# Low-rank causal rotary attention followed by a mixture-of-experts feed-forward layer

A Trainium2 kernel in raw Bass, and a series of changes to it. Each change is traced through the code, then its result is given.

The kernel runs 16 batches as a software pipeline in which every engine walks the same turns, the compute engines in 16 steps each, and semaphores alone order the engines. For each head, `head_scores` puts key-by-query scores into one of the two banks of `ST_PS`; two extra rows of `QK` carry the negative row maximum. The scalar engine writes the Exp of columns 0 to 3 * P into one of four `prob` slots, and gpsimd zeroes the entries whose key lies after the query in the first and third block with `affine_select` and increments `s_masked`. `head_values` then multiplies `prob` by `vpad`, which holds each head's values with a block of ones, so `PV_PS` collects numerators and denominators over a group of eight heads. After the last batch the same banks serve the expert layers, chunk by chunk.

## The inputs

The reference program's inputs, by name, type and shape:

~~~text
L0_attn_x: float32 [16, 256, 128]
L0_attn_W_kv: float32 [128, 32]
L0_attn_g_kv: float32 [32]
L0_attn_W_kdec: float32 [32, 128]
L0_attn_W_vdec: float32 [32, 128]
L0_attn_W_q: float32 [128, 64]
L0_attn_W_qdec: float32 [64, 128]
L0_attn_W_krope: float32 [128, 512]
L0_attn_W_qrope: float32 [64, 512]
L0_attn_W_o: float32 [128, 128]
L0_ffn_Wg: float32 [128, 8]
L0_ffn_W1: float32 [8, 128, 512]
L0_ffn_b1: float32 [8, 512]
L0_ffn_W2: float32 [8, 512, 128]
L0_ffn_b2: float32 [8, 128]
L0_ffn_Ws1: float32 [128, 512]
L0_ffn_bs1: float32 [512]
L0_ffn_Ws2: float32 [512, 128]
L0_ffn_bs2: float32 [128]
~~~

## The kernel

This version passes the check below. Parts that the changes do not touch are left out, as marked.

~~~python
from contextlib import ExitStack
import concourse.bass as bass
from concourse import mybir
F32 = mybir.dt.float32
F32R = mybir.dt.float32r
BF16 = mybir.dt.bfloat16
ALU = mybir.AluOpType
ACT = mybir.ActivationFunctionType
AX = mybir.AxisListType
P = 128
B, T, C = 16, 256, 128
NT = T // P
TILES = B * NT
H, DC, DR = 16, 8, 32
D = DC + DR
HD = H * DC
RKV, RQ = 32, 64
E, F = 8, 512
FC = F // P
NE = E + 1
SCALE = float(D) ** -0.5
NEG = -1.0e30
KQ = 3 * D
KK = KQ + 2
GH = H // 2
GW = GH * DC
SMW = RKV + RQ + E
DIAG = P + DC
LN_EPS, RMS_EPS, TOP_EPS = 1e-5, 1e-6, 1e-9
SMALL_STEPS, ROT_STEPS = 13, 2 * (4 + 2)
INIT = 1 + NT * 2 + NT + 5
STEPS = H
SHIFT = 3
PV_LAG = 2
UNITS_AT = {
# ... lines 36 to 42 left out
UNITS = [u for s in sorted(UNITS_AT) for u in UNITS_AT[s]]
MT_STEP = 1
PROJ_AT = {1: ("q", 0), 3: ("q", 1), 5: ("k", 0), 7: ("k", 1)}
ROT_AT = {2: ("q", 0), 4: ("q", 1), 6: ("k", 0), 8: ("k", 1)}
HIGH_AT = {3: ("q", 0), 5: ("q", 1), 6: ("k", 0), 9: ("k", 1)}
XN_STEP, NORM_STEP, XT_STEP, SM_STEP, QK_STEP = 8, 6, 9, 11, 15
BY_DVE = (("t", 0, "q", 0), ("t", 0, "q", 4), ("t", 1, "k", 4), ("t", 1, "q", 4))
INV_STEP = 8
WO_STEP = 9
B_UNITS = len(UNITS) + 1
B_FREES = len(UNITS) // 2
PROJ_UNITS = 4 * NT
def units_until(what):
    return UNITS.index(what) + 1
def by_dve(what):
    return what in BY_DVE
def order_of(side, j):
    return list(PROJ_AT.values()).index((side, j))
def bank_of(what):
    return units_until(what) % 2
def uses_until(what, bank):
    return (units_until(what) + bank) // 2
def at_least(eng, sem, value):
    if isinstance(value, int) and value <= 0:
        return
    eng.wait_ge(sem, value)
def known(b, last=B - 1):
    return not isinstance(b, int) or 0 <= b <= last
class Chain:
    def __init__(self, eng, sem, b, per_batch):
        self.eng, self.sem, self.b, self.per, self.n = eng, sem, b, per_batch, 0
    def add(self, ins):
        self.n += 1
        ins.then_inc(self.sem, 1)
        return self.n
    def need(self, n=None):
        self.eng.wait_ge(self.sem, self.b * self.per + (self.n if n is None else n))
def build(nc, x, W_kv, g_kv, W_kdec, W_vdec, W_q, W_qdec, W_krope, W_qrope, W_o,
# ... lines 81 to 83 left out
    parts_d = nc.dram_tensor("xn_parts", (P, 2, B * T), F32R).ap()
    with ExitStack() as ctx:
        def sb(name, shape, dt):
            return ctx.enter_context(nc.sbuf_tensor(name, shape, dt))
        def sem(name):
            return ctx.enter_context(nc.semaphore(name))
        xres = sb("xres", [P, TILES, C], F32)
        lg = sb("lg", [P, TILES, E], F32)
        with ExitStack() as raw:
            w2 = raw.enter_context(nc.sbuf_tensor("w2", [P, NE, FC, C], F32))
            w1raw = raw.enter_context(nc.sbuf_tensor("w1raw", [P, E, F], F32))
# ... lines 95 to 103 left out
        wkv = sb("wkv", [3 * RKV, 2 * HD], F32R)
        ident = sb("ident", [P, P], F32)
        identr = sb("identr", [P, P], F32R)
        identb = sb("identb", [P, P], BF16)
        mask_qk = sb("mask_qk", [P, P], BF16)
        cosx = sb("cosx", [P, NT, D], F32)
        sins = sb("sins", [P, NT, DR], F32)
        QK = sb("QK", [P, 2, 2, H, T], F32R)
        stk = {(s, j): sb(f"stk_{s}{j}", [P, H, KQ if s == "q" else KK], F32R)
               for s in "qk" for j in range(NT)}
        vpad = sb("vpad", [P, NT * H * P + P], F32)
        vraw = sb("vraw", [P, 2, NT, HD], F32)
        prob = sb("prob", [P, 4, 3 * P], F32)
        r = {s: sb(f"rot_{s}", [P, H, D], F32) for s in "qk"}
        t2 = sb("t2", [P, H, DR], F32)
        st6 = sb("st6", [P, NT, 6], F32)
        mv = sb("mv", [P, NT, 2], F32)
        rstd = sb("rstd", [P, NT], F32)
        mhalf = sb("mhalf", [P, NT], F32)
        unit = sb("unit", [P, H], F32)
        pace = sb("pace", [P, 1], F32)
        pace_pool = sb("pace_pool", [P, 1], F32)
        xn = sb("xn", [P, NT, C], F32)
        xhl = sb("xhl", [P, 2, 2, T], F32R)
        smt = sb("smt", [P, NT, SMW], F32)
        sq = sb("sq", [P, NT, RKV], F32)
        ss = sb("ss", [P, NT], F32)
        rs = sb("rs", [P, NT], F32)
        qs = sb("qs", [P, NT, 2, RQ], F32R)
        ks = sb("ks", [P, NT, 3, RKV], F32R)
        qsT = sb("qsT", [2 * RQ, NT, P], F32R)
        ksT = sb("ksT", [3 * RKV, NT, P], F32R)
        mx = sb("mx", [P, 3, H], F32)
        nhl = sb("nhl", [P, NT, 2, H], F32R)
        mT = sb("mT", [2 * H, T], F32R)
        numden = sb("numden", [P, 2, T], F32)
        num, den = numden[:, 0, :], numden[:, 1, :]
        oT = sb("oT", [P, T], F32)
        cw = sb("cw", [P, TILES, NE], F32)
        rsm = sb("rsm", [P, 3, TILES], F32)
        raw_kr = r["q"][:, :, :].rearrange("p h d -> p (h d)")[:, 0:H * DR]
        raw_qr = r["k"][:, :, :].rearrange("p h d -> p (h d)")[:, 0:H * DR]
        raw_sm = t2[:, :, :].rearrange("p h d -> p (h d)")[:, 0:SMW]
# ... lines 147 to 150 left out
        braw = numden[0:NE * FC, 0, 0:P]
        w1p = QK[:, 0, :, :, :].rearrange("p a h t -> p a (h t)")[:, :, 0:E * F]
        tile512 = lambda n: vpad[:, n * 4 * P:(n + 1) * 4 * P]
        act = [tile512(c) for c in range(FC)]
        w_rep = [tile512(FC + n) for n in range(2)]
        y_w, y_sum = tile512(FC + 2), tile512(FC + 3)
        aparts = QK[:, 1, :, :, :].rearrange("p a h t -> p (a h t)")[:, 0:2 * 2 * FC * 4 * P]\
            .rearrange("p (n a c t) -> p n a c t", n=2, a=2, c=FC)
        xc = [stk["q", n][:, :, :].rearrange("p h k -> p (h k)")[:, 0:2 * 4 * P]
# ... lines 160 to 173 left out
        banks = [ctx.enter_context(nc.psum_tensor(f"bank{i}", [P, 512], F32)) for i in range(8)]
        B_PS, ST_PS, PV_PS = banks[2:4], banks[4:6], banks[6:8]
        def diagonal(start):
            return vpad[:, start:start + GH * DIAG].rearrange("p (h c) -> p h c", c=DIAG)[:, :, 0:DC]
        def w1_part(e, part, start, n):
            return w1p[:, part, e * F + start:e * F + start + n] if e < E else ws1[:, part, start:start + n]
        def w2_part(e, part, c):
            if part:
                return w2lo[:, e, c, :]
            return w2hi[:, e, c, :] if e < E else w2hi_s[:, c, :]
        N_X = 4
        XL = TILES // N_X
# ... lines 186 to 201 left out
        s_xh = sem("xn_high_ready")
        s_xl = sem("xn_low_ready")
        s_xst = [sem(f"xn_parts{i}_stored") for i in range(2)]
        s_smh = sem("small_high_read")
        s_small = sem("small_stacks_ready")
        s_smT = sem("small_stacks_turned")
        s_afill = sem("small_bank_filled")
        s_pfill = sem("projection_bank_filled")
        s_pfree = [sem(f"projection_bank{i}_free") for i in range(2)]
        s_bfill = sem("stack_bank_filled")
        s_bfree = [sem(f"stack_bank{i}_free") for i in range(2)]
        s_rot = {s: sem(f"rotated_{s}") for s in "qk"}
        s_v = sem("values_ready")
        s_hi = {s: sem(f"high_{s}_stacked") for s in "qk"}
        s_dup = {s: sem(f"high_{s}_stacked_again") for s in "qk"}
        s_lo = {s: sem(f"low_{s}_stacked") for s in "qk"}
        s_nm = sem("negative_max_ready")
        s_mT = sem("max_rows_ready")
        s_mrow = sem("max_rows_placed")
        s_st = sem("scores_done")
        s_exp = sem("probs_ready")
        s_masked = sem("probs_masked")
        s_pv = sem("head_values_done")
        s_vp = sem("values_placed")
        s_ev = sem("group_values_read")
        s_oT = sem("attention_normed")
        s_wo = sem("attention_projected")
        s_acc = sem("attention_added")
        c_a = sem("dve_small_steps")
        c_r = sem("dve_rotation_steps")
        c_b = sem("dve_second_tile_maxima")
        c_n = sem("dve_negative_max_high")
        c_c = sem("dve_sum_inverted")
        c_s = sem("dve_setup_steps")
        s_w1h = sem("w1_high_ready")
        s_w1l = sem("w1_low_ready")
        s_ws = sem("shared_weights_loaded")
        c_rt = sem("dve_router_steps")
        s_rt = sem("router_logits_less_max")
        s_exr = sem("router_exp_ready")
        s_cw = sem("chunk_weights_ready")
        s_xc = [sem(f"xn_chunk{i}_loaded") for i in range(2)]
        s_l1 = sem("hidden_done")
# ... lines 245 to 265 left out
        CHUNKS = TILES // 4
        WA_LOADS = 4 + 5
        WM_LOADS = 7
        def run_turns(eng, body):
            for b in (-3, -2, -1, 0, 1):
                body(b, b % 2)
            with eng.Fori(1, 6) as g:
                for par in range(2):
                    body(g * 2 + par, par)
            for b in (12, 13, 14, 15, 16):
                body(b, b % 2)
        def run_chunks(eng, body):
            body(0)
            with eng.Fori(1, CHUNKS // 2) as g:
                body(g)
        def stored_before(b, par):
            return 8 * (b - par)
        def scores_of(b, s):
            return (b, s - SHIFT) if s >= SHIFT else (b - 1, s - SHIFT + H)
        def values_of(b, s):
            return (b, s - SHIFT - PV_LAG) if s >= SHIFT + PV_LAG else (b - 1, s - SHIFT - PV_LAG + H)
        @block.sync
        def _(sp):
# ... lines 289 to 293 left out
            for dst, src, n in ((raw_qr, W_qrope, 2), (raw_qd, W_qdec, 2), (raw_kv[:, 0:HD], W_kdec, 3),
                                (raw_kv[:, HD:2 * HD], W_vdec, 3), (g_rep, g_kv.rearrange("(r a) -> r a", a=1), 3)):
                rows, cols = src.shape
                sp.dma_start(dst[0:n * rows, :], src.unsqueeze(0).to_broadcast([n, rows, cols])).then_inc(s_wa, 16)
            rope_v = rope.rearrange("(j p) c -> p j c", p=P)
            sp.dma_start(cosx[:, :, :], rope_v[:, :, 0:D]).then_inc(s_wr, 16)
# ... lines 300 to 311 left out
            def turn(b, par):
                if known(b):
                    sp.wait_ge(s_mT, b + 1)
                    sp.dma_start(QK[KQ:KK, par, 0, :, :].bitcast(F32), mT[:, :].bitcast(F32)).then_inc(s_mrow, 16)
                if known(b + 3):
                    at = slice((b + 3) * T, (b + 4) * T) if isinstance(b, int) else bass.ds(sp.snap((b + 3) * T), T)
                    sp.wait_ge(s_xh, b + 4)
                    sp.wait_ge(s_xl, b + 4)
                    sp.wait_ge(s_x[0], 16)
                    sp.dma_start(parts_d[:, :, at].bitcast(F32), xhl[:, (par + 1) % 2, :, :].bitcast(F32)).then_inc(s_xst[(par + 1) % 2], 16)
# ... lines 322 to 325 left out
            def load_chunk(n, at):
                sp.dma_start(xc[n].bitcast(F32), parts_d[:, :, at].bitcast(F32)).then_inc(s_xc[n], 16)
            def store_chunk(g, n):
                at = slice((2 * g + n) * 4, (2 * g + n + 1) * 4) if isinstance(g, int) else \
                    bass.ds(sp.snap(g * 8 + 4 * n), 4)
                sp.wait_ge(s_fin, g * 2 + n + 1)
                sp.wait_ge(s_x[0], 16)
                sp.dma_start(out_d[:, at, :], xres[:, at, :]).then_inc(s_out, 16)
# ... lines 334 to 346 left out
            sp.wait_ge(s_out, 16 * CHUNKS)
        @block.gpsimd
        def _(pool):
            nc.gpsimd.memset(ident[:, :], 0.0).then_inc(s_const, 1)
            nc.gpsimd.memset(mask_qk[:, :], 0.0).then_inc(s_const, 1)
            nc.gpsimd.memset(tri8[:, :, :], 1.0).then_inc(s_const, 1)
            pool.wait_ge(s_const, 3)
            nc.gpsimd.affine_select(out=ident[:, :], in_=ident[:, :], compare_op=ALU.not_equal, fill=1.0,
                                    base=0, pattern=[[-1, P]], channel_multiplier=1).then_inc(s_const, 1)
            nc.gpsimd.affine_select(out=mask_qk[:, :], in_=mask_qk[:, :], compare_op=ALU.is_ge, fill=NEG,
                                    base=0, pattern=[[-1, P]], channel_multiplier=1).then_inc(s_const, 1)
            nc.gpsimd.affine_select(out=tri8[:, :, :], in_=tri8[:, :, :], compare_op=ALU.is_gt, fill=0.0,
                                    base=0, pattern=[[1, E], [-1, E]], channel_multiplier=0).then_inc(s_const, 1)
            nc.gpsimd.memset(vpad[:, :], 0.0).then_inc(s_init, 1)
            pool.wait_ge(s_init, 1)
            for n in range(NT * 2):
                ones = diagonal(n * GH * P + GW)
                nc.gpsimd.memset(ones, 1.0).then_inc(s_init, 1)
            for j in range(NT):
                nc.gpsimd.memset(stk["k", j][:, :, KQ:KK].bitcast(F32), 1.0).then_inc(s_init, 1)
            nc.gpsimd.memset(wsm[:, :].bitcast(F32), 0.0).then_inc(s_init, 1)
            nc.gpsimd.memset(wqb[:, :, :].bitcast(F32), 0.0).then_inc(s_init, 1)
            nc.gpsimd.memset(cw[:, :, E:NE], 0.1).then_inc(s_init, 1)
            nc.gpsimd.memset(mhalf[:, :], -0.5).then_inc(s_init, 1)
            nc.gpsimd.memset(unit[:, :], 1.0).then_inc(s_init, 1)
            pool.wait_ge(s_init, INIT)
            def place(b, g, par):
                if g == 0:
                    pool.wait_ge(s_v, NT * (b + 1))
                at_least(pool, s_pv, (b - 1) * H + (g + 1) * GH)
                for j in range(NT):
                    nc.gpsimd.tensor_tensor(
                        diagonal((j * H + g * GH) * P),
                        vraw[:, par, j, g * GW:(g + 1) * GW].rearrange("p (h d) -> p h d", d=DC),
                        unit[:, 0:GH].unsqueeze(2).to_broadcast([P, GH, DC]), ALU.mult).then_inc(s_vp, 1)
            def stack_low(b, side, j):
                low = 2 if side == "q" else 1
                pool.wait_ge(s_hi[side], b * NT + j + 1)
                nc.gpsimd.tensor_tensor(stk[side, j][:, :, low * D:(low + 1) * D], r[side][:, :, :],
                                        stk[side, j][:, :, 0:D], ALU.subtract).then_inc(s_lo[side], 1)
            def stack_again(b, side, j):
                again = 1 if side == "q" else 2
                pool.wait_ge(s_hi[side], b * NT + j + 1)
                nc.gpsimd.tensor_tensor(stk[side, j][:, :, again * D:(again + 1) * D], stk[side, j][:, :, 0:D],
                                        unit[:, :].unsqueeze(2).to_broadcast([P, H, D]), ALU.mult).then_inc(s_dup[side], 1)
            def turn(b, par):
                for s in range(STEPS):
                    bb, h = scores_of(b, s)
                    if known(bb):
                        at_least(pool, s_masked, bb * H + h)
                        pool.wait_ge(s_exp, bb * H + h + 1)
                        nc.gpsimd.tensor_tensor(pace_pool[:, :], unit[:, 0:1], unit[:, 0:1], ALU.mult)
                        blocks = prob[:, h % 4, :].rearrange("p (a q) -> p a q", a=3)[:, 0:3:2, :]
                        nc.gpsimd.affine_select(out=blocks, in_=blocks, compare_op=ALU.is_ge, fill=0.0, base=0,
                                                pattern=[[0, 2], [1, P]], channel_multiplier=-1).then_inc(s_masked, 1)
                    if known(b) and s == 0:
                        place(b, 0, par)
                    if known(b) and s == SHIFT + PV_LAG - 1:
                        place(b, 1, par)
                    if known(b + 2) and s in HIGH_AT:
                        stack_low(b + 2, *HIGH_AT[s])
                    if known(b + 2) and s - 1 in HIGH_AT:
                        stack_again(b + 2, *HIGH_AT[s - 1])
                    if known(b + 3) and s == NORM_STEP:
                        pool.wait_ge(s_var, b + 4)
                        nc.gpsimd.tensor_tensor(rstd[:, :], rstd[:, :], mhalf[:, :], ALU.pow).then_inc(s_rstd, 1)
                    if known(b + 3) and s == SM_STEP + 1:
                        pool.wait_ge(s_ms, b + 4)
                        nc.gpsimd.tensor_tensor(rs[:, :], rs[:, :], mhalf[:, :], ALU.pow).then_inc(s_rs, 1)
            run_turns(pool, turn)
            pool.wait_ge(s_bfill, B * B_UNITS)
            nc.gpsimd.memset(pick.bitcast(F32), 0.0).then_inc(s_pick, 1)
            for n in range(2):
                pool.wait_ge(s_pick, n + 1)
                nc.gpsimd.affine_select(out=pick, in_=pick.bitcast(F32), compare_op=ALU.not_equal, fill=1.0,
                                        base=-n * NE, pattern=[[-1, NE], [0, P]], channel_multiplier=1).then_inc(s_pick, 1)
        @block.scalar
        def _(sc):
            act_f = nc.scalar.activation
            sc.wait_ge(s_const, 6)
            act_f(identr[:, :], ident[:, :], ACT.Copy).then_inc(s_cast, 1)
            act_f(identb[:, :], ident[:, :], ACT.Copy).then_inc(s_cast, 1)
            def turn(b, par):
                for s in range(STEPS):
                    bb, h = scores_of(b, s)
                    if known(bb):
                        n = bb * H + h
                        sc.wait_ge(s_st, n + 1)
                        at_least(sc, s_pv, n - 3)
                        act_f(prob[:, h % 4, :], ST_PS[h % 2][:, 0:3 * P], ACT.Exp, scale=SCALE).then_inc(s_exp, 1)
                    bb, h = values_of(b, s)
                    if known(bb) and h % GH == GH - 1:
                        g = h // GH
                        rows = slice(g * GW, (g + 1) * GW)
                        sc.wait_ge(s_pv, bb * H + h + 1)
                        at_least(sc, s_oT, bb)
                        act_f(num[rows], PV_PS[g][0:GW, 0:T], ACT.Copy).then_inc(s_ev, 1)
                        act_f(den[rows], PV_PS[g][GW:2 * GW, 0:T], ACT.Copy).then_inc(s_ev, 1)
                    if isinstance(b, int) and b == -1 and s == 0:
                        sc.wait_ge(s_biasT, 1)
                        act_f(bias1[:, :], banks[1][:, 0:NE * FC], ACT.Copy).then_inc(s_bias, 1)
                    if s == MT_STEP and known(b):
                        sc.wait_ge(s_bfill, (b + 1) * B_UNITS)
                        at_least(sc, s_mrow, 16 * b)
                        act_f(mT[:, :], B_PS[0][0:2 * H, 0:T], ACT.Copy).then_inc(s_mT, 1)
                    if known(b + 1):
                        for what in UNITS_AT.get(s, ()):
                            if what[0] == "s" or by_dve(what):
                                continue
                            _, j, side, h0 = what
                            rows = KK if side == "k" else KQ
                            bank = bank_of(what)
                            sc.wait_ge(s_bfill, (b + 1) * B_UNITS + units_until(what))
                            at_least(sc, s_st, (b - 1) * H + h0 + 4)
                            act_f(QK[0:rows, (par + 1) % 2, "qk".index(side), h0:h0 + 4, j * P:(j + 1) * P],
                                  B_PS[bank][0:rows, :].rearrange("p (h t) -> p h t", h=4),
                                  ACT.Copy).then_inc(s_bfree[bank], 1)
                    if known(b + 2) and s in ROT_AT:
                        side, j = ROT_AT[s]
                        n = (b + 2) * NT + j
                        if side == "k":
                            sc.wait_ge(s_pfill, (b + 2) * PROJ_UNITS + 2 * order_of(side, j) + 1)
                            at_least(sc, s_vp, 2 * NT * (b + 1))
                            act_f(vraw[:, par, j, :], banks[0][:, HD:2 * HD], ACT.Copy).then_inc(s_v, 1)
                            at_least(sc, s_lo["k"], n)
                            act_f(r["k"][:, :, 0:DC], banks[0][:, 0:HD].rearrange("p (h d) -> p h d", h=H),
                                  ACT.Copy).then_inc(s_pfree[0], 1)
                    if known(b + 2) and s in HIGH_AT:
# ... lines 475 to 479 left out
                        at_least(sc, s_bfill, (b + 1) * B_UNITS + units_until(("t", j, side, H - 4)) if known(b + 1) else 0)
                        act_f(stk[side, j][:, :, 0:D], r[side][:, :, :], ACT.Copy).then_inc(s_hi[side], 1)
                    if known(b + 3) and s == XT_STEP:
                        sc.wait_ge(s_afill, (b + 3) * 3 + 1)
                        at_least(sc, s_xst[(par + 1) % 2], stored_before(b + 3, (par + 1) % 2))
                        at_least(sc, s_pfill, (b + 2) * PROJ_UNITS)
                        act_f(xhl[:, (par + 1) % 2, 0, :], banks[0][:, 0:T], ACT.Copy).then_inc(s_xh, 1)
                    if known(b + 3) and s == SM_STEP:
                        sc.wait_ge(s_afill, (b + 3) * 3 + 2)
# ... lines 489 to 498 left out
                    if isinstance(b, int) and b == B - 2 and s == 1:
                        sc.wait_ge(s_rt, 1)
                        act_f(pr, pr, ACT.Exp).then_inc(s_exr, 1)
                    if isinstance(b, int) and b == B - 1:
                        if 5 <= s < 5 + E:
                            e = s - 5
                            if e == 0:
                                sc.wait_ge(s_wm, 16 * WM_LOADS)
                                sc.wait_ge(s_st, (B - 1) * H)
                            act_f(w1_part(e, 0, 0, F), w1raw[:, e, :], ACT.Copy).then_inc(s_w1h, 1)
                        if 7 <= s:
                            for e in ((s - 7,) if s < STEPS - 1 else (E, )):
# ... lines 511 to 513 left out
                                else:
                                    sc.wait_ge(s_bfill, B * B_UNITS)
                                act_f(dst, w2[:, e, :, :], ACT.Copy).then_inc(s_w2h, 1)
            run_turns(sc, turn)
            def copy_spread(M, slot):
                sc.wait_ge(s_rep, M + 1)
                at_least(sc, s_yw, M - 1)
                act_f(w_rep[slot], banks[6][:, :], ACT.Copy).then_inc(s_repc, 1)
            def chunks(g):
                for n in range(2):
                    for e in range(NE):
                        m = n * NE + e
                        M = g * (2 * NE) + m
                        for c in range(FC):
                            k = e * FC + c
                            sc.wait_ge(s_l1, M * FC + c + 1)
                            at_least(sc, s_alo, (M - 1) * FC + c + 1)
                            act_f(act[c], banks[c][:, :], ACT.Silu, bias=bias1[:, k:k + 1]).then_inc(s_act[c], 1)
                            for d in ((), (0,), (1,), (2, 3))[c]:
                                if d == 0:
                                    at_least(sc, s_l2, M - 1)
                                sc.wait_ge(s_act[d], M + 1)
                                act_f(aparts[:, m % 2, 0, d, :], act[d], ACT.Copy).then_inc(s_ahi, 1)
                        if e == 0:
                            sc.wait_ge(s_cwt, g * 2 + n + 1)
                            act_f(cwT, banks[7][0:2 * NE, :], ACT.Copy).then_inc(s_cwe, 1)
                        if e > 0:
                            copy_spread(M - 1, (m - 1) % 2)
                        if isinstance(g, int) and m == 1:
                            sc.wait_ge(s_ws, 16)
                            act_f(w1_part(E, 0, 0, F), ws1raw, ACT.Copy).then_inc(s_w1h, 1)
                    copy_spread(g * (2 * NE) + (n + 1) * NE - 1, ((n + 1) * NE - 1) % 2)
            run_chunks(sc, chunks)
        @block.vector
        def _(dve):
            V = nc.vector
# ... lines 550 to 588 left out
            def normalised(b):
                i = b * NT
                dve.wait_ge(s_rstd, b + 1)
                at_least(dve, s_afill, 3 * b - 2)
                for j in range(NT):
                    at = slice(i + j, i + j + 1) if isinstance(b, int) else bass.ds(i + j, 1)
                    V.tensor_scalar(xn[:, j:j + 1, :], xres[:, at, :], mv[:, j, 0:1], rstd[:, j:j + 1],
                                    ALU.subtract, ALU.mult).then_inc(s_xn, 1)
            def small_products(b, steps):
                low = banks[1][:, :].rearrange("p (j c) -> p j c", j=NT)
# ... lines 599 to 610 left out
                steps.need()
                V.tensor_scalar(rs[:, :], ss[:, :], 1.0 / RKV, RMS_EPS, ALU.mult, ALU.add).then_inc(s_ms, 1)
            def small_stacks(b, steps):
                kv, qc = smt[:, :, 0:RKV], smt[:, :, RKV:RKV + RQ]
                dve.wait_ge(s_rs, b + 1)
                steps.add(V.tensor_tensor(kv, kv, rs[:, :].unsqueeze(2).to_broadcast([P, NT, RKV]), ALU.mult))
                steps.need()
                steps.add(V.tensor_copy(ks[:, :, 0:3:2, :], kv.unsqueeze(2).to_broadcast([P, NT, 2, RKV])))
                steps.need()
                steps.add(V.tensor_tensor(ks[:, :, 1, :], kv, ks[:, :, 0, :], ALU.subtract))
                V.tensor_tensor(qs[:, :, 1, :], qc, qs[:, :, 0, :], ALU.subtract).then_inc(s_small, 1)
            def rotate(b, side, j, steps):
# ... lines 623 to 648 left out
                V.tensor_tensor(out[:, :, DC:D], out[:, :, DC:D], t2[:, :, :], ALU.add).then_inc(s_rot[side], 1)
            def turned(ps, hs, j, steps, bank):
                hh, n = DR // 2, hs.stop - hs.start
                steps.add(V.tensor_tensor(t2[:, hs, 0:hh], ps[:, :, hh:DR],
                                          sins[:, j, 0:hh].unsqueeze(1).to_broadcast([P, n, hh]), ALU.mult))
                V.tensor_tensor(t2[:, hs, hh:DR], ps[:, :, 0:hh],
                                sins[:, j, hh:DR].unsqueeze(1).to_broadcast([P, n, hh]), ALU.mult)\
                    .then_inc(s_pfree[bank], 1)
            def place_stack(b, what, par):
                _, j, side, h0 = what
                rows = KK if side == "k" else KQ
                bank = bank_of(what)
                dve.wait_ge(s_bfill, b * B_UNITS + units_until(what))
                at_least(dve, s_st, (b - 2) * H + h0 + 4)
                V.tensor_copy(QK[0:rows, par, "qk".index(side), h0:h0 + 4, j * P:(j + 1) * P],
                              B_PS[bank][0:rows, :].rearrange("p (h t) -> p h t", h=4)).then_inc(s_bfree[bank], 1)
# ... lines 665 to 713 left out
            def turn(b, par):
                small = Chain(dve, c_a, b + 3, SMALL_STEPS)
                rot = Chain(dve, c_r, b + 2, ROT_STEPS)
                for s in range(STEPS):
                    if known(b - 1) and s == INV_STEP:
# ... lines 719 to 721 left out
                        at_least(dve, s_wo, b - 1)
                        V.tensor_tensor(oT[:, :], num, den, ALU.mult).then_inc(s_oT, 1)
                    if known(b - 1) and s == WO_STEP + 1:
                        dve.wait_ge(s_wo, b)
# ... lines 726 to 730 left out
                    if known(b + 1):
# ... lines 732 to 742 left out
                        if s == max(UNITS_AT):
# ... lines 744 to 747 left out
                            at_least(dve, s_bfill, (b + 1) * B_UNITS)
                            V.tensor_scalar(nhl[:, :, 0, :], mx[:, 0:NT, :], -1.0, None, ALU.mult).then_inc(c_n, 1)
                            dve.wait_ge(c_n, b + 2)
                            V.scalar_tensor_tensor(out=nhl[:, :, 1, :], in0=mx[:, 0:NT, :], scalar=-1.0,
                                                   in1=nhl[:, :, 0, :], op0=ALU.mult, op1=ALU.subtract).then_inc(s_nm, 1)
                    if known(b + 3):
                        if s == NORM_STEP:
# ... lines 755 to 777 left out
            def w2_low(e):
                dve.wait_ge(s_w2h, e + 1)
                high = w2hi[:, e, :, :] if e < E else w2hi_s
                V.tensor_tensor(w2lo[:, e, :, :], w2[:, e, :, :], high, ALU.subtract).then_inc(s_w2l, 1)
# ... lines 782 to 789 left out
            def add_expert(g, n, e):
                m = n * NE + e
                M = g * (2 * NE) + m
                dve.wait_ge(s_l2, M + 1)
                dve.wait_ge(s_repc, M + 1)
                at_least(dve, s_ys, M)
                V.tensor_tensor(y_w, banks[4 + m % 2][:, :], w_rep[m % 2], ALU.mult).then_inc(s_yw, 1)
                dve.wait_ge(s_yw, M + 1)
                if e == 0:
                    dve.wait_ge(s_b2, g * 2 + n + 1)
                    at_least(dve, s_tr, g * 2 + n)
                V.tensor_tensor(y_sum, y_w, banks[7][:, :] if e == 0 else y_sum, ALU.add).then_inc(s_ys, 1)
            def finish(g, n):
                chunk = slice(g * 8 + 4 * n, g * 8 + 4 * n + 4) if isinstance(g, int) else bass.ds(g * 8 + 4 * n, 4)
                dve.wait_ge(s_tr, g * 2 + n + 1)
                V.tensor_tensor(xres[:, chunk, :], banks[7][:, :].rearrange("p (i c) -> p i c", i=4),
                                xres[:, chunk, :], ALU.add).then_inc(s_fin, 1)
            def chunks(g):
                for n in range(2):
# ... lines 809 to 814 left out
                    for e in range(NE):
                        m = n * NE + e
                        M = g * (2 * NE) + m
# ... lines 818 to 825 left out
                        if e > 0:
                            add_expert(g, n, e - 1)
                        if isinstance(g, int) and m == 1:
                            dve.wait_ge(s_w1h, NE)
                            V.tensor_tensor(w1_part(E, 1, 0, F), ws1raw, w1_part(E, 0, 0, F),
                                            ALU.subtract).then_inc(s_w1l, 1)
                    add_expert(g, n, NE - 1)
            run_chunks(dve, chunks)
            finish(CHUNKS // 2 - 1, 1)
        @block.tensor
        def _(pe):
            mm = nc.tensor.matmul
            pe.wait_ge(s_const, 6)
            pe.wait_ge(s_cast, 2)
            pe.wait_ge(s_wsplit, 1)
            def head_scores(b, h, par):
                ps, n = ST_PS[h % 2], b * H + h
                q, k = QK[0:KK, par, 0, h, :], QK[0:KK, par, 1, h, :]
                if h == 0:
                    pe.wait_ge(s_mrow, 16 * (b + 1))
                at_least(pe, s_exp, n - 1)
                mm(ps[:, P:3 * P], k[:, P:T], q, start=True, stop=True, skip_group_check=True)
                mm(ps[:, 0:T], k[:, 0:P], q, start=True, stop=True, skip_group_check=True).then_inc(s_st, 1)
            def head_values(b, h):
                g, ps = h // GH, PV_PS[h // GH]
                if h % GH == 0:
                    pe.wait_ge(s_vp, (2 * b + g + 1) * NT)
                    at_least(pe, s_ev, 4 * b - 2 + 2 * g)
                    if g == 1:
                        at_least(pe, s_acc, b)
                pe.wait_ge(s_masked, b * H + h + 1)
                p = prob[:, h % 4, :]
                mm(ps[:, 0:T], vpad[:, h * P:(h + 1) * P], p[:, 0:T], start=(h % GH == 0), stop=False)
                mm(ps[:, P:T], vpad[:, (H + h) * P:(H + h + 1) * P], p[:, T:3 * P],
                   start=False, stop=(h % GH == GH - 1)).then_inc(s_pv, 1)
            def output_projection(b):
                pe.wait_ge(s_oT, b + 1)
                for j in range(NT):
                    ins = mm(PV_PS[1][:, j * P:(j + 1) * P], oT[:, j * P:(j + 1) * P], wo[:, :], start=True, stop=True)
                ins.then_inc(s_wo, 1)
            def turn_stacks(b, what):
                _, j, side, h0 = what
                rows = KK if side == "k" else KQ
                u, bank = UNITS.index(what), bank_of(what)
                if h0 == 0:
                    pe.wait_ge(s_dup[side], b * NT + j + 1)
                    pe.wait_ge(s_lo[side], b * NT + j + 1)
                at_least(pe, s_bfree[bank], b * B_FREES + u // 2)
                if u == 1:
                    at_least(pe, s_mT, b)
                for i in range(4):
                    ins = nc.tensor.transpose(B_PS[bank][0:rows, i * P:(i + 1) * P].bitcast(F32R),
                                              stk[side, j][:, h0 + i, 0:rows], identr[:, :])
                ins.then_inc(s_bfill, 1)
            def scores_for_max(b, what, par):
                h, u, bank = what[1], UNITS.index(what), bank_of(what)
                ps = B_PS[bank]
                q, k = QK[0:KQ, par, 0, h, :], QK[0:KQ, par, 1, h, :]
                last = max((("t", j, side, h // 4 * 4) for j in range(NT) for side in "qk"), key=UNITS.index)
                for i in range(2):
                    n = max(u // 2 if i == bank else 0, uses_until(last, i) if h % 4 == 0 else 0)
                    if n:
                        pe.wait_ge(s_bfree[i], b * B_FREES + n)
                mm(ps[:, 0:T], q[:, 0:P], k, start=True, stop=False, skip_group_check=True)
                mm(ps[:, P:3 * P], q[:, P:T], k, start=True, stop=False, skip_group_check=True)
                diag = ps[:, 0:3 * P].rearrange("p (a c) -> p a c", a=3)[:, 0:3:2, :]
                mm(diag, identb[:, :], mask_qk[:, :].unsqueeze(1).to_broadcast([P, 2, P]), start=False, stop=True,
                   skip_group_check=True).then_inc(s_bfill, 1)
            def turn_maxima(b):
                pe.wait_ge(s_nm, b + 1)
                pe.wait_ge(s_bfree[0], (b + 1) * B_FREES)
                for j in range(NT):
                    ins = nc.tensor.transpose(B_PS[0][0:2 * H, j * P:(j + 1) * P].bitcast(F32R),
                                              nhl[:, j, :, :].rearrange("p a h -> p (a h)"), identr[:, :])
                ins.then_inc(s_bfill, 1)
            def project(b, side, j, par):
# ... lines 902 to 905 left out
                if side == "q":
                    for half in range(2):
                        bank = 1 - half
                        at_least(pe, s_pfree[bank], k0)
                        hs = slice(half * GH, (half + 1) * GH)
                        ps = banks[bank][:, 0:GH * D]
                        mm(ps, qrow, wqa[:, hs, :].rearrange("p h d -> p (h d)"), start=True, stop=False)
                        mm(ps, qrow, wqb[:, hs, :].rearrange("p h d -> p (h d)"), start=False, stop=True)\
                            .then_inc(s_pfill, 1)
                else:
                    pe.wait_ge(s_pfree[0], k0)
                    mm(banks[0][:, 0:2 * HD], kvrow, wkv[:, :], start=True, stop=True).then_inc(s_pfill, 1)
                    pe.wait_ge(s_pfree[1], k0)
                    mm(banks[1][:, :], xh, wkr[:, 0, :], start=True, stop=False)
                    mm(banks[1][:, :], xl, wkr[:, 0, :], start=False, stop=False)
                    mm(banks[1][:, :], xh, wkr[:, 1, :], start=False, stop=True).then_inc(s_pfill, 1)
            def values_and_projection(b, s):
                bb, h = values_of(b, s)
# ... lines 924 to 933 left out
            def turn(b, par):
                for s in range(STEPS):
                    bb, h = scores_of(b, s)
                    if known(bb):
                        head_scores(bb, h, par if s >= SHIFT else (par + 1) % 2)
                    if isinstance(b, int) and b == -1 and s == 0:
                        pe.wait_ge(s_wb, 16 * 2)
                        nc.tensor.transpose(banks[1][:, 0:NE * FC], braw, ident[0:NE * FC, 0:NE * FC]).then_inc(s_biasT, 1)
                        pe.wait_ge(s_bias, 1)
                    if s == MT_STEP and known(b):
                        turn_maxima(b)
                    for i, what in enumerate(UNITS_AT.get(s, ())):
                        if i == 1:
                            values_and_projection(b, s)
                        if known(b + 1):
                            if what[0] == "t":
                                turn_stacks(b + 1, what)
                            else:
                                scores_for_max(b + 1, what, (par + 1) % 2)
                    if len(UNITS_AT.get(s, ())) < 2:
                        values_and_projection(b, s)
                    if known(b + 2) and s in PROJ_AT:
                        project(b + 2, *PROJ_AT[s], par)
                    if known(b + 3):
                        if s == XT_STEP:
                            pe.wait_ge(s_xn, NT * (b + 4))
                            at_least(pe, s_pfree[0], 4 * (b + 3))
                            for j in range(NT):
                                ins = nc.tensor.transpose(banks[0][:, j * P:(j + 1) * P], xn[:, j, :], ident[:, :])
                            ins.then_inc(s_afill, 1)
                        if s == SM_STEP:
                            pe.wait_ge(s_xl, b + 4)
                            at_least(pe, s_pfree[1], 4 * (b + 3))
                            for j in range(NT):
                                for a in range(2):
                                    ins = mm(banks[1][:, j * T:(j + 1) * T],
                                             xhl[:, (par + 1) % 2, a, j * P:(j + 1) * P], wsm[:, :],
                                             start=(a == 0), stop=(a == 1))
                            ins.then_inc(s_afill, 1)
                        if s == QK_STEP:
                            pe.wait_ge(s_small, b + 4)
                            for j in range(NT):
                                nc.tensor.transpose(banks[0][:, j * P:(j + 1) * P].bitcast(F32R),
                                                    qs[:, j, :, :].rearrange("p a r -> p (a r)"), identr[:, :])
                            for j in range(NT):
                                ins = nc.tensor.transpose(banks[0][0:3 * RKV, (NT + j) * P:(NT + j + 1) * P].bitcast(F32R),
                                                          ks[:, j, :, :].rearrange("p a r -> p (a r)"), identr[:, :])
                            ins.then_inc(s_afill, 1)
# ... lines 982 to 992 left out
            run_turns(pe, turn)
            pe.wait_ge(s_exp, H * B)
            pe.wait_ge(s_ev, 4 * B)
            pe.wait_ge(s_acc, B)
            def spread(g, n, e):
                m = n * NE + e
                at_least(pe, s_repc, g * (2 * NE) + m)
                mm(banks[6][:, :], pick[:, e, :], cwT, start=True, stop=True).then_inc(s_rep, 1)
            def expert_out(g, n, e):
                m = n * NE + e
                M = g * (2 * NE) + m
# ... lines 1004 to 1013 left out
            def turn_sum(g, n):
                pe.wait_ge(s_ys, g * (2 * NE) + (n + 1) * NE)
                for i in range(4):
                    ins = nc.tensor.transpose(banks[7][:, i * P:(i + 1) * P], y_sum[:, i * P:(i + 1) * P], ident[:, :])
                ins.then_inc(s_tr, 1)
# ... lines 1019 to 1050 left out
_INS = ['L0_attn_x', 'L0_attn_W_kv', 'L0_attn_g_kv', 'L0_attn_W_kdec', 'L0_attn_W_vdec', 'L0_attn_W_q',
        'L0_attn_W_qdec', 'L0_attn_W_krope', 'L0_attn_W_qrope', 'L0_attn_W_o', 'L0_ffn_Wg', 'L0_ffn_W1',
        'L0_ffn_b1', 'L0_ffn_W2', 'L0_ffn_b2', 'L0_ffn_Ws1', 'L0_ffn_bs1', 'L0_ffn_Ws2', 'L0_ffn_bs2']
def rope_table(np):
    inv_freq = 1.0 / 10000.0 ** (np.arange(0, DR, 2, dtype=np.float32) / DR)
    freqs = np.outer(np.arange(T, dtype=np.float32), inv_freq)
    cos, sin = np.cos(freqs), np.sin(freqs)
    return np.concatenate([np.ones((T, DC)), cos, cos, -sin, sin], -1).astype(np.float32)
def kernel(**inputs):
# ... lines 1060 to 1064 left out
    for name in _INS:
        a = np.ascontiguousarray(inputs[name])
        arrays[f"in_{name}"] = a
        args.append(nc.dram_tensor(f"in_{name}", a.shape, mybir.dt.from_np(a.dtype), kind="ExternalInput").ap())
    table = rope_table(np)
    arrays["in_rope"] = table
    args.append(nc.dram_tensor("in_rope", table.shape, F32, kind="ExternalInput").ap())
    args.append(nc.dram_tensor("out", (B, T, C), F32, kind="ExternalOutput").ap())
# ... lines 1073 to 1076 left out
~~~

## The check

Each version is built for the chip and then run in the instruction-level simulator with its race detector on. The run must end, and the outputs must be finite and agree with the reference within bounds. A version can fail by a data race (a PSUM bank conflict among them), a semaphore race, a deadlock, NaN or inf, wrong values, a read of memory that it has not written, or a refusal by the build. The simulator fills memory that was never written with NaN and refuses most reads of bytes that still belong to an earlier tile.

## Change 1, to the kernel above

~~~diff
--- before.py
+++ after.py
@@ -122,7 +122,6 @@
         mhalf = sb("mhalf", [P, NT], F32)
         unit = sb("unit", [P, H], F32)
         pace = sb("pace", [P, 1], F32)
-        pace_pool = sb("pace_pool", [P, 1], F32)
         xn = sb("xn", [P, NT, C], F32)
         xhl = sb("xhl", [P, 2, 2, T], F32R)
         smt = sb("smt", [P, NT, SMW], F32)
@@ -220,7 +219,6 @@
         s_mrow = sem("max_rows_placed")
         s_st = sem("scores_done")
         s_exp = sem("probs_ready")
-        s_masked = sem("probs_masked")
         s_pv = sem("head_values_done")
         s_vp = sem("values_placed")
         s_ev = sem("group_values_read")
@@ -391,14 +389,6 @@
                                         unit[:, :].unsqueeze(2).to_broadcast([P, H, D]), ALU.mult).then_inc(s_dup[side], 1)
             def turn(b, par):
                 for s in range(STEPS):
-                    bb, h = scores_of(b, s)
-                    if known(bb):
-                        at_least(pool, s_masked, bb * H + h)
-                        pool.wait_ge(s_exp, bb * H + h + 1)
-                        nc.gpsimd.tensor_tensor(pace_pool[:, :], unit[:, 0:1], unit[:, 0:1], ALU.mult)
-                        blocks = prob[:, h % 4, :].rearrange("p (a q) -> p a q", a=3)[:, 0:3:2, :]
-                        nc.gpsimd.affine_select(out=blocks, in_=blocks, compare_op=ALU.is_ge, fill=0.0, base=0,
-                                                pattern=[[0, 2], [1, P]], channel_multiplier=-1).then_inc(s_masked, 1)
                     if known(b) and s == 0:
                         place(b, 0, par)
                     if known(b) and s == SHIFT + PV_LAG - 1:
@@ -844,8 +834,11 @@
                 if h == 0:
                     pe.wait_ge(s_mrow, 16 * (b + 1))
                 at_least(pe, s_exp, n - 1)
-                mm(ps[:, P:3 * P], k[:, P:T], q, start=True, stop=True, skip_group_check=True)
-                mm(ps[:, 0:T], k[:, 0:P], q, start=True, stop=True, skip_group_check=True).then_inc(s_st, 1)
+                mm(ps[:, P:3 * P], k[:, P:T], q, start=True, stop=False, skip_group_check=True)
+                mm(ps[:, 0:T], k[:, 0:P], q, start=True, stop=False, skip_group_check=True)
+                diag = ps[:, 0:3 * P].rearrange("p (a c) -> p a c", a=3)[:, 0:3:2, :]
+                mm(diag, mask_qk[:, :], identb[:, :].unsqueeze(1).to_broadcast([P, 2, P]), start=False, stop=True,
+                   skip_group_check=True).then_inc(s_st, 1)
             def head_values(b, h):
                 g, ps = h // GH, PV_PS[h // GH]
                 if h % GH == 0:
@@ -853,7 +846,7 @@
                     at_least(pe, s_ev, 4 * b - 2 + 2 * g)
                     if g == 1:
                         at_least(pe, s_acc, b)
-                pe.wait_ge(s_masked, b * H + h + 1)
+                pe.wait_ge(s_exp, b * H + h + 1)
                 p = prob[:, h % 4, :]
                 mm(ps[:, 0:T], vpad[:, h * P:(h + 1) * P], p[:, 0:T], start=(h % GH == 0), stop=False)
                 mm(ps[:, P:T], vpad[:, (H + h) * P:(H + h + 1) * P], p[:, T:3 * P],
~~~

The change drops the gpsimd masking of prob with s_masked and pace_pool, and adds the causal mask to the scores by a third matmul in head_scores. Two things are to be checked: whether both diagonal blocks of ps still have their written-bits set when the mask matmul accumulates, and whether s_exp alone orders head_values after the last write to its prob slot.

Each bank of `ST_PS` is `[P, 512]` in F32, which is 2 KiB per partition. The first matmul writes columns 128 to 383 with `start=True` and sets their bits. The second, `mm(ps[:, 0:T], k[:, 0:P], q, start=True, ...)`, writes columns 0 to 255. The Trainium skill's page "PSUM — Partial Sum Buffer" states that a start clears the bits of the whole bank on the quadrants written and leaves the data. Only columns 0 to 255 then have their bits set. `diag` covers 0 to 127 and 256 to 383. The mask is added in the first block, but in the second the bits are clear, so the bare mask overwrites the scores of key tile 1 against query tile 1.

The Exp waits for `s_pv` at n - 3, so head n - 4 has left the slot, and then increments `s_exp`. `head_values` waits for `b * H + h + 1`, which is that head's Exp. This place holds.

The overwritten block becomes 1 for every allowed key and 0 elsewhere. Queries 128 to 255 weigh the keys from 128 on without their scores.

Verdict: it gives wrong values.

Result: the version gave wrong values.

~~~text
output 0 (16, 256, 128): relative error 8.311e-02 (under 2e-2 is asked for); farthest at (14, 154, 21): -0.622389554977417 for 0.16617035865783691
~~~

## Change 2, to the kernel above

~~~diff
--- before.py
+++ after.py
@@ -844,8 +844,11 @@
                 if h == 0:
                     pe.wait_ge(s_mrow, 16 * (b + 1))
                 at_least(pe, s_exp, n - 1)
-                mm(ps[:, P:3 * P], k[:, P:T], q, start=True, stop=True, skip_group_check=True)
-                mm(ps[:, 0:T], k[:, 0:P], q, start=True, stop=True, skip_group_check=True).then_inc(s_st, 1)
+                mm(ps[:, 0:T], k[:, P:T], q, start=True, stop=False, skip_group_check=True)
+                mm(ps[:, T:2 * T], k[:, 0:P], q, start=False, stop=False, skip_group_check=True)
+                diag = ps[:, P:3 * P].rearrange("p (a c) -> p a c", a=2)
+                mm(diag, mask_qk[:, :], identb[:, :].unsqueeze(1).to_broadcast([P, 2, P]), start=False, stop=True,
+                   skip_group_check=True).then_inc(s_st, 1)
             def head_values(b, h):
                 g, ps = h // GH, PV_PS[h // GH]
                 if h % GH == 0:
~~~

The change makes head_scores place key tile 1 before key tile 0 in ps and add the mask by matmul to the two middle blocks, leaving the Exp, the gpsimd masking and head_values alone. Two things are to be checked: whether ps[:, 0:3 * P] holds the blocks that affine_select and head_values expect in prob, and whether the second matmul, with start=False, overwrites ps[:, T:2 * T].

Counted in blocks of P columns, the first matmul fills ps with key tile 1 by query tile 0, then key tile 1 by query tile 1. The second fills key tile 0 by query tile 0, then key tile 0 by query tile 1. The Exp still reads `ST_PS[h % 2][:, 0:3 * P]`, so prob receives the first three, and key tile 0 by query tile 1 in columns 384 to 511 is never read. `affine_select` treats block 0 as a diagonal, but that is key tile 1 by query tile 0. `head_values` multiplies `vpad[:, h * P:(h + 1) * P]`, the values of key tile 0, by `p[:, 0:T]`, which holds weights of key tile 1. It multiplies the values of key tile 1 by `p[:, T:3 * P]`, which holds key tile 0 by query tile 0.

The first matmul's `start=True` clears the bits of all 512 columns and sets 0 to 255. The second finds 256 to 511 clear and overwrites them, and the mask then adds on set bits, so this place holds.

Weights and values belong to different keys for both query tiles, and the attention output is wrong.

Verdict: it gives wrong values.

Result: the version gave wrong values.

~~~text
output 0 (16, 256, 128): relative error 2.485e-01 (under 2e-2 is asked for); farthest at (12, 128, 68): -2.768345594406128 for 0.8907499313354492
~~~

## Change 3, to the kernel above

~~~diff
--- before.py
+++ after.py
@@ -122,7 +122,6 @@
         mhalf = sb("mhalf", [P, NT], F32)
         unit = sb("unit", [P, H], F32)
         pace = sb("pace", [P, 1], F32)
-        pace_pool = sb("pace_pool", [P, 1], F32)
         xn = sb("xn", [P, NT, C], F32)
         xhl = sb("xhl", [P, 2, 2, T], F32R)
         smt = sb("smt", [P, NT, SMW], F32)
@@ -220,7 +219,6 @@
         s_mrow = sem("max_rows_placed")
         s_st = sem("scores_done")
         s_exp = sem("probs_ready")
-        s_masked = sem("probs_masked")
         s_pv = sem("head_values_done")
         s_vp = sem("values_placed")
         s_ev = sem("group_values_read")
@@ -391,14 +389,6 @@
                                         unit[:, :].unsqueeze(2).to_broadcast([P, H, D]), ALU.mult).then_inc(s_dup[side], 1)
             def turn(b, par):
                 for s in range(STEPS):
-                    bb, h = scores_of(b, s)
-                    if known(bb):
-                        at_least(pool, s_masked, bb * H + h)
-                        pool.wait_ge(s_exp, bb * H + h + 1)
-                        nc.gpsimd.tensor_tensor(pace_pool[:, :], unit[:, 0:1], unit[:, 0:1], ALU.mult)
-                        blocks = prob[:, h % 4, :].rearrange("p (a q) -> p a q", a=3)[:, 0:3:2, :]
-                        nc.gpsimd.affine_select(out=blocks, in_=blocks, compare_op=ALU.is_ge, fill=0.0, base=0,
-                                                pattern=[[0, 2], [1, P]], channel_multiplier=-1).then_inc(s_masked, 1)
                     if known(b) and s == 0:
                         place(b, 0, par)
                     if known(b) and s == SHIFT + PV_LAG - 1:
@@ -433,7 +423,7 @@
                         n = bb * H + h
                         sc.wait_ge(s_st, n + 1)
                         at_least(sc, s_pv, n - 3)
-                        act_f(prob[:, h % 4, :], ST_PS[h % 2][:, 0:3 * P], ACT.Exp, scale=SCALE).then_inc(s_exp, 1)
+                        act_f(prob[:, h % 4, :], ST_PS[h % 2][:, P:4 * P], ACT.Exp, scale=SCALE).then_inc(s_exp, 1)
                     bb, h = values_of(b, s)
                     if known(bb) and h % GH == GH - 1:
                         g = h // GH
@@ -844,8 +834,11 @@
                 if h == 0:
                     pe.wait_ge(s_mrow, 16 * (b + 1))
                 at_least(pe, s_exp, n - 1)
-                mm(ps[:, P:3 * P], k[:, P:T], q, start=True, stop=True, skip_group_check=True)
-                mm(ps[:, 0:T], k[:, 0:P], q, start=True, stop=True, skip_group_check=True).then_inc(s_st, 1)
+                mm(ps[:, 0:T], k[:, P:T], q, start=True, stop=False, skip_group_check=True)
+                mm(ps[:, T:2 * T], k[:, 0:P], q, start=False, stop=False, skip_group_check=True)
+                diag = ps[:, P:3 * P].rearrange("p (a c) -> p a c", a=2)
+                mm(diag, mask_qk[:, :], identb[:, :].unsqueeze(1).to_broadcast([P, 2, P]), start=False, stop=True,
+                   skip_group_check=True).then_inc(s_st, 1)
             def head_values(b, h):
                 g, ps = h // GH, PV_PS[h // GH]
                 if h % GH == 0:
@@ -853,10 +846,10 @@
                     at_least(pe, s_ev, 4 * b - 2 + 2 * g)
                     if g == 1:
                         at_least(pe, s_acc, b)
-                pe.wait_ge(s_masked, b * H + h + 1)
+                pe.wait_ge(s_exp, b * H + h + 1)
                 p = prob[:, h % 4, :]
-                mm(ps[:, 0:T], vpad[:, h * P:(h + 1) * P], p[:, 0:T], start=(h % GH == 0), stop=False)
-                mm(ps[:, P:T], vpad[:, (H + h) * P:(H + h + 1) * P], p[:, T:3 * P],
+                mm(ps[:, 0:T], vpad[:, h * P:(h + 1) * P], p[:, P:3 * P], start=(h % GH == 0), stop=False)
+                mm(ps[:, P:T], vpad[:, (H + h) * P:(H + h + 1) * P], p[:, 0:P],
                    start=False, stop=(h % GH == GH - 1)).then_inc(s_pv, 1)
             def output_projection(b):
                 pe.wait_ge(s_oT, b + 1)
~~~

The change masks scores by a matmul into reordered ps blocks, removes the gpsimd masking, and adapts the Exp and head_values to the new order. Two things are to be checked: whether each start=False matmul in head_scores finds the written-bits it needs to overwrite or accumulate, and whether the prob columns that head_values pairs with each vpad tile hold that tile's keys and queries.

The first matmul has `start=True` and writes columns 0 to 255 of a 512-column bank. By the Trainium skill's page "PSUM — Partial Sum Buffer" it clears the bits of the whole bank and sets those of its output. The second finds 256 to 511 clear, overwrites them and sets their bits. The mask matmul covers 128 to 383, all set, so it adds. Those blocks are key tile 1 by query tile 1 and key tile 0 by query tile 0. `mask_qk` has NEG where the column exceeds the row; as the stationary operand it is transposed, so NEG falls where key exceeds query. The wait for `s_exp` at n - 1 means head n - 2 has been read from this bank.

The Exp reads columns 128 to 511, so prob holds key tile 1 by query tile 1, then key tile 0 by query tiles 0 and 1. `head_values` pairs `vpad[:, h * P:(h + 1) * P]` with `p[:, P:3 * P]` for all 256 queries, and the tile at H + h with `p[:, 0:P]` for queries 128 to 255. Its wait for `s_exp` at `b * H + h + 1` follows that Exp.

Verdict: it passes the check.

Result: the version passed the check.

## Change 4, on top of change 3

~~~diff
--- before.py
+++ after.py
@@ -423,7 +423,7 @@
                         n = bb * H + h
                         sc.wait_ge(s_st, n + 1)
                         at_least(sc, s_pv, n - 3)
-                        act_f(prob[:, h % 4, :], ST_PS[h % 2][:, P:4 * P], ACT.Exp, scale=SCALE).then_inc(s_exp, 1)
+                        act_f(prob[:, h % 4, :], ST_PS[h % 2][:, 0:3 * P], ACT.Exp, scale=SCALE).then_inc(s_exp, 1)
                     bb, h = values_of(b, s)
                     if known(bb) and h % GH == GH - 1:
                         g = h // GH
~~~

The change moves the Exp's source from ps columns P to 4 * P to columns 0 to 3 * P, and leaves head_scores and head_values as they are. Two things are to be checked: whether the three blocks that reach prob are those that head_values pairs with the two vpad tiles, and whether every diagonal block that head_values reads from prob carries the mask added by head_scores.

In the version it starts from, `head_scores` fills `ps[:, 0:T]` from `k[:, P:T]` and `ps[:, T:2 * T]` from `k[:, 0:P]`. In blocks of P columns, ps holds key tile 1 by query tile 0, key tile 1 by query tile 1, key tile 0 by query tile 0, key tile 0 by query tile 1. The new source `ST_PS[h % 2][:, 0:3 * P]` brings the first three to prob, and the fourth is lost. `head_values` multiplies `vpad[:, h * P:(h + 1) * P]`, the values of key tile 0, by `p[:, P:3 * P]`. For query tile 0 that is key tile 1 by query tile 1, so query i gets the weights of query i + 128, applied to the values of other keys. For query tile 1 it is key tile 0 by query tile 0.

The mask lies on `ps[:, P:3 * P]`, which is now prob columns 128 to 383. The second matmul takes `p[:, 0:P]` as its diagonal, but that block is key tile 1 by query tile 0 and has no mask. This second fault comes after the first, since the matmul on key tile 0 is issued before it.

Verdict: it gives wrong values.

Result: the version gave wrong values.

~~~text
output 0 (16, 256, 128): relative error 2.191e-01 (under 2e-2 is asked for); farthest at (11, 5, 51): 1.2712984085083008 for -1.2315003871917725
~~~
